# A change to a kernel

A Trainium2 kernel in raw Bass. Each change is traced through the code before it is run; then its result is given, and at the end why.

## The inputs

From the reference program:

~~~python
kernel_name = 'mk_recurrent_d1_jaxref_r4_e008f3'
_drawn_inputs = setup_inputs
def setup_inputs(seed: int=0):
    np.random.seed(seed)
    _w = jnp.asarray
    def _L0_attn_setup():
        import jax, jax.numpy as jnp
        import numpy as np
        D_MODEL = 256
        N_STATE = 256
        def _ssm_scan(A, B_x):
            a = jnp.broadcast_to(A, B_x.shape)
            def combine(c1, c2):
                a1, b1 = c1
                a2, b2 = c2
                return (a1 * a2, a2 * b1 + b2)
            _, h = jax.lax.associative_scan(combine, (a, B_x), axis=1)
            return h
        key = jax.random.key(seed)
        k_x, k_A, k_Bw, k_Bb, k_Cw, k_Cb = jax.random.split(key, 6)
        x = jax.random.normal(k_x, (8, 512, D_MODEL), dtype=jnp.float32)
        log_A = jax.random.normal(k_A, (N_STATE,), dtype=jnp.float32) * 0.1 - 1.0
        bnd_B = 1.0 / np.sqrt(D_MODEL)
        B_w = jax.random.uniform(k_Bw, (N_STATE, D_MODEL), minval=-bnd_B, maxval=bnd_B, dtype=jnp.float32)
        B_b = jax.random.uniform(k_Bb, (N_STATE,), minval=-bnd_B, maxval=bnd_B, dtype=jnp.float32)
        bnd_C = 1.0 / np.sqrt(N_STATE)
        C_w = jax.random.uniform(k_Cw, (D_MODEL, N_STATE), minval=-bnd_C, maxval=bnd_C, dtype=jnp.float32)
        C_b = jax.random.uniform(k_Cb, (D_MODEL,), minval=-bnd_C, maxval=bnd_C, dtype=jnp.float32)
        return {'x': x, 'log_A': log_A, 'B_w': B_w, 'B_b': B_b, 'C_w': C_w, 'C_b': C_b}
    _L0_attn_in = _L0_attn_setup()
    def _L0_ffn_setup():
        import jax, jax.numpy as jnp
        import numpy as np
        B, S, H, I, E, TOP_K = (1, 512, 256, 512, 8, 2)
        key = jax.random.key(seed)
        ks = jax.random.split(key, 6)
        x = jax.random.normal(ks[0], (B, S, H), dtype=jnp.float32)
        Wr = jax.random.normal(ks[1], (H, E), dtype=jnp.float32) * (1.0 / np.sqrt(H))
        br = jnp.zeros((E,), dtype=jnp.float32)
        W1 = jax.random.normal(ks[2], (E, H, I), dtype=jnp.float32) * (1.0 / np.sqrt(H))
        W3 = jax.random.normal(ks[3], (E, H, I), dtype=jnp.float32) * (1.0 / np.sqrt(H))
        W2 = jax.random.normal(ks[4], (E, I, H), dtype=jnp.float32) * (1.0 / np.sqrt(I))
        return {'x': x, 'Wr': Wr, 'br': br, 'W1': W1, 'W3': W3, 'W2': W2}
    _L0_ffn_in = _L0_ffn_setup()
    _d = {'L0_attn_x': _L0_attn_in['x'], 'L0_attn_log_A': _L0_attn_in['log_A'], 'L0_attn_B_w': _L0_attn_in['B_w'], 'L0_attn_B_b': _L0_attn_in['B_b'], 'L0_attn_C_w': _L0_attn_in['C_w'], 'L0_attn_C_b': _L0_attn_in['C_b'], 'L0_ffn_Wr': _L0_ffn_in['Wr'], 'L0_ffn_br': _L0_ffn_in['br'], 'L0_ffn_W1': _L0_ffn_in['W1'], 'L0_ffn_W3': _L0_ffn_in['W3'], 'L0_ffn_W2': _L0_ffn_in['W2']}
    _x0 = _d['L0_attn_x']
    _d['L0_attn_x'] = jax.random.normal(jax.random.fold_in(jax.random.key(seed), 1), (8, 1024, 256), dtype=_x0.dtype)
    del _x0
    return _d
def setup_inputs(seed=0):
    import zlib
    import numpy as np
    out = dict(_drawn_inputs(seed))
    spreads = {'L0_ffn_br': (0.0, 0.293)}
    factors = {'L0_attn_log_A': 64.0, 'L0_attn_B_b': 8.0, 'L0_attn_C_b': 6.491}
    for name, (base, spread) in spreads.items():
        noise = np.random.default_rng([zlib.crc32(name.encode()), seed]).standard_normal(out[name].shape)
        drawn = base * np.exp(spread * noise) if base else spread * noise
        out[name] = jnp.asarray(drawn.astype(out[name].dtype))
    for name, factor in factors.items():
        out[name] = (out[name] * factor).astype(out[name].dtype)
    return out
~~~

## The kernel

This version passes the check below. Parts that the changes do not touch are left out, as marked.

~~~python
from contextlib import ExitStack, contextmanager
import concourse.bass as bass
from concourse import mybir
P = 128
BATCH, SEQ, D = 8, 1024, 256
E, I = 8, 512
N_STATE = 256
EPS = 1e-5
T = BATCH * SEQ
TILES = T // P
CT = 4
CHUNKS = TILES // CT
CW = CT * P
KD = D // P
ROW = D + 2
KI = I // P
KN = N_STATE // P
TW = 2 * P
EXP_TILES = 2 * T // TW + E - 1
SLOT_TILES = EXP_TILES * TW // P
SLOTS = SLOT_TILES * P
PAIRS = 2 * TILES
W_COLS = 2 * KD * I + KI * D
W3_AT, W2_AT = KD * I, 2 * KD * I
W_PARTS = ((0, KD * I), (W3_AT, KD * I), (W2_AT, KI * D))
LO_AT = W2_AT
LN_GROUPS = ((0, 1), (1, 2)) + tuple((c, c + 2) for c in range(2, CHUNKS, 2))
LN_GROUP = [n for n, (a, b) in enumerate(LN_GROUPS) for c in range(a, b)]
XN_HOME = CHUNKS - 2
SECOND_USE = CHUNKS - 4
LOADS_FIRST = 8
DVE_TILES = [(0,) if c % 2 == 0 or c == CHUNKS - 1 else () for c in range(CHUNKS)]
POOL_TILES = [(1,) if c % 2 == 0 or c == CHUNKS - 1 else (0, 1) for c in range(CHUNKS)]
ACT_TILES = (2, 3)
DVE_DONE = [sum(1 for t in DVE_TILES[:c + 1] if t) for c in range(CHUNKS)]
Q = 32
LOWEST = -3.0e38
XG_RING, Y_RING, OH_RING = 4, 2, 3
CB_ROWS = (0, 32)
S_BANKS = ((0, 1), (2, 3), (4, 6), (5, 7))
ZERO_PARTS = 4
BX_ORDER = (2, 3, 4, 5, 0, 1, *range(6, CHUNKS))
BX_EARLY, BX_BEFORE, BX_AFTER = 4, 9, 12
BX_BESIDE = (5, 6, 7, 9, 10, 11, 13, 14)
EARLY_BANKS = (5, 7)
BATCH_TILES = 4
BATCHES = TILES // BATCH_TILES
@contextmanager
def loop(eng, start, end, step):
    with eng.Fori(0, (end - start) // step) as n:
        yield n * step + start
def build(nc, x, log_A, B_w, B_b, C_w, C_b, Wr, br, W1, W3, W2, out):
    f32, f32r, bf16, i32 = mybir.dt.float32, mybir.dt.float32r, mybir.dt.bfloat16, mybir.dt.int32
    ALU, ACT, AX = mybir.AluOpType, mybir.ActivationFunctionType, mybir.AxisListType
    x_v = x.rearrange("b (j p) d -> p (b j) d", p=P)
    out_v = out.rearrange("b (j p) d -> p (b j) d", p=P)
    xn_rows = nc.dram_tensor("xn_rows", [T + TW, ROW], f32).ap()
    xn_v = xn_rows[0:T, 0:D].rearrange("(j p) d -> p j d", p=P)
    weights_v = xn_rows[0:T, D:ROW].rearrange("(j p) k -> p j k", p=P)
    y_rows = nc.dram_tensor("y_rows", [T + TW, D], f32).ap()
    y_v = y_rows[0:T, :].rearrange("(j p) d -> p j d", p=P)
    ctx = ExitStack()
    with ctx:
        def sb(name, shape, dt, where=ctx):
            return where.enter_context(nc.sbuf_tensor(name, shape, dt))
        def sem(name):
            return ctx.enter_context(nc.semaphore(name))
        x_sb = sb("x_sb", [P, TILES, D], f32)
# ... lines 69 to 95 left out
            hbuf = sb("hbuf", [P, KI * TW], f32, mid)
            hh = sb("hh", [P, 2, KI * TW], f32r, mid)
            hl = sb("hl", [P, 2, KI * TW], f32r, mid)
            y_sb = sb("y_sb", [P, Y_RING, 2, D], f32, mid)
            y_low = sb("y_low", [P, 2, D], f32, mid)
            w_slot = sb("w_slot", [P, SLOT_TILES], f32, mid)
        with ExitStack() as tail:
            pick = sb("pick", [P, P], f32r, tail)
            Cb_rows = sb("Cb_rows", [P, 2 * D], f32r, tail)
            Cb_hi = sb("Cb_hi", [P, D], f32r, tail)
            Cw_raw = sb("Cw_raw", [P, KD, N_STATE], f32, tail)
            CwT = sb("CwT", [P, KN * D], f32, tail)
            Cb_raw = sb("Cb_raw", [P, D], f32, tail)
            pad_to_weights = sb("pad_to_weights", [P, W_COLS - 2 * KN * D - 4 * D - P], f32, tail)
            yy = sb("yy", [P, CHUNKS, CT * D], f32, tail)
        del pad_to_weights
        def xn_of(c):
            home = c - SECOND_USE if SECOND_USE <= c < XN_HOME else c
            part = h_sb[:, home * CT * D:(home + 1) * CT * D] if c < XN_HOME else scratch[:, (c - XN_HOME) * CT * D:(c - XN_HOME + 1) * CT * D]
            return part.rearrange("p (t d) -> p t d", t=CT)
        def wait_home(eng, c):
            if c == SECOND_USE:
                eng.wait_ge(xn_stored[0], 32)
                eng.wait_ge(xnT_psum, XN_HOME - SECOND_USE)
        zeros = xnT[:, 2, 0, 0:ROW]
        tab = [h_sb[:, SECOND_USE * CT * D + n * 512:SECOND_USE * CT * D + (n + 1) * 512] for n in range(4)]
        cursor = [(BATCH - 1) * KN * SEQ]
        def late(cols, dt=f32):
            at = cursor[0]
            cursor[0] += cols
            assert cursor[0] <= BATCH * KN * SEQ
            v = h_sb[:, at:at + cols]
            return v if dt == f32 else v.bitcast(dt)
        Bw_raw = xnT[:, CHUNKS - 1, 0, :].rearrange("p (k d) -> p k d", k=KN)
        root, newton = xnT[:, CHUNKS - 1, 1, 0:TILES], xnT[:, CHUNKS - 1, 1, TILES:3 * TILES]
        before = late(P)
# ... lines 132 to 146 left out
        logitsT = late(2 * CW)
        def one_hot_places(flat, tiles, cols):
            return flat[:, 0:tiles * 2 * cols].rearrange("p (n c k) -> p n c k", n=tiles, k=2)
        edge_L = one_hot_places(logitsT[:, 0:CW].bitcast(bf16), 2, P)
# ... lines 151 to 162 left out
        bank = [ctx.enter_context(nc.psum_tensor(f"bank{n}", [P, 512], f32)) for n in range(8)]
# ... lines 164 to 194 left out
        gate_psum, up_psum, silu_ready, h_ready = sem("gate_psum"), sem("up_psum"), sem("silu_ready"), sem("h_ready")
# ... lines 196 to 199 left out
        scan_done = sem("scan_done")
        c_loaded, rows_cleared, CwT_psum = sem("c_loaded"), sem("rows_cleared"), sem("CwT_psum")
        CwT_ready, Cb_hi_ready, Cb_ready = sem("CwT_ready"), sem("Cb_hi_ready"), sem("Cb_ready")
        y_loaded = [sem(f"y_loaded{c}") for c in range(CHUNKS)]
        s_psum = sem("s_psum")
        g_ready, u_ready, out_ready = sem("g_ready"), sem("u_ready"), sem("out_ready")
        out_stored = sem("out_stored")
        def h_half(g0, q):
            return h_sb[:, bass.ds(g0 * SEQ, KN * SEQ)].rearrange("p (m s) -> p m s", m=KN)[:, :, q * CW:(q + 1) * CW]
        def wait_apart(eng, semaphore, value):
            eng.wait_ge(semaphore, value)
            eng.sem_inc(waits_passed, 1)
        def w_part(n, low):
            at, cols = W_PARTS[n]
            if n == 2:
                return W_sb[:, 2 * at:2 * (at + cols)].rearrange("p (k s d) -> p k s d", k=KI, s=2)[:, :, low, :]
            return W_sb[:, low * LO_AT + at:low * LO_AT + at + cols]
        def raw_part(n):
            at, cols = W_PARTS[n]
            return raw[:, at:at + cols].rearrange("p (k d) -> p k d", k=KI) if n == 2 else raw[:, at:at + cols]
        block = ctx.enter_context(nc.Block())
        @block.sync
        def _(eng):
            def wait_xn(c):
                eng.wait_ge(xn_dve_ready, DVE_DONE[c])
                eng.wait_ge(xn_pool_ready, c + 1)
                eng.wait_ge(xn_act_ready, c + 1)
            def load_x(c):
                eng.dma_start(x_sb[:, c * CT:(c + 1) * CT, :], x_v[:, c * CT:(c + 1) * CT, :]).then_inc(x_loaded[c], 16)
            def store_xn(c):
                wait_xn(c)
                eng.dma_start(xn_v[:, c * CT:(c + 1) * CT, :], xn_of(c)).then_inc(xn_stored[c // 2], 16)
            for c in range(LOADS_FIRST):
                load_x(c)
            for c in range(CHUNKS):
                store_xn(c)
                if c + LOADS_FIRST < CHUNKS:
                    load_x(c + LOADS_FIRST)
            W_v = (W1.rearrange("e (k p) i -> p e k i", p=P), W3.rearrange("e (k p) i -> p e k i", p=P),
                   W2.rearrange("e (k p) d -> p e k d", p=P))
            def zero_rows():
                eng.wait_ge(zeros_ready, 1)
                for n in range(ZERO_PARTS):
                    j = TILES // ZERO_PARTS
                    eng.dma_start(y_v[:, n * j:(n + 1) * j, :], zeros[:, 0:D].unsqueeze(1).broadcast_to([P, j, D])).then_inc(rows_zeroed, 16)
                for rows in (xn_rows, y_rows):
                    cols = rows.shape[1]
                    eng.dma_start(rows[T:T + TW, :].rearrange("(t p) d -> p t d", p=P),
                                  zeros[:, 0:cols].unsqueeze(1).broadcast_to([P, 2, cols])).then_inc(rows_zeroed, 16)
            zero_rows()
            eng.wait_ge(bx_psum, 2 * (BX_ORDER.index(1) + 1))
            for e in range(E):
                for n, (at, cols) in enumerate(W_PARTS):
                    if e:
                        eng.wait_ge(w_low[n], e)
                    elif n == 2:
                        eng.wait_ge(rows_zeroed, 16 * (ZERO_PARTS + 2))
                    k = W_v[n].shape[2]
                    eng.dma_start(raw[:, at:at + cols].rearrange("p (k i) -> p k i", k=k), W_v[n][:, e, :, :]).then_inc(raw_loaded[n], 16)
            for n in range(3):
                eng.wait_ge(w_low[n], E)
            eng.dma_start(Cw_raw[:, :, :], C_w.rearrange("(k p) n -> p k n", p=P)).then_inc(c_loaded, 16)
            for row in CB_ROWS:
                eng.dma_start(Cb_raw[row:row + 1, :], C_b.rearrange("(a n) -> a n", a=1)).then_inc(c_loaded, 16)
            eng.wait_ge(tile_done, EXP_TILES)
            for q in range(Y_RING):
                eng.wait_ge(y_stored[q], 32 * len(range(q, EXP_TILES, Y_RING)))
            for c in range(CHUNKS):
                eng.dma_start(yy[:, c, :].rearrange("p (t d) -> p t d", t=CT), y_v[:, c * CT:(c + 1) * CT, :]).then_inc(y_loaded[c], 16)
            for c in range(CHUNKS - 1):
                eng.wait_ge(out_ready, 2 * c + 2)
                eng.dma_start(out_v[:, c * CT:(c + 1) * CT, :], x_sb[:, c * CT:(c + 1) * CT, :]).then_inc(out_stored, 16)
            for n in range(2):
                at = (CHUNKS - 1) * CT + n * CT // 2
                eng.wait_ge(out_ready, 2 * CHUNKS - 1 + n)
                eng.dma_start(out_v[:, at:at + CT // 2, :], x_sb[:, at:at + CT // 2, :]).then_inc(out_stored, 16)
            eng.wait_ge(out_stored, 16 * (CHUNKS + 1))
        @block.gpsimd
        def _(eng):
            done = [0]
            def link(ins):
                done[0] += 1
                ins.then_inc(pool_step, 1)
                eng.wait_ge(pool_step, done[0])
            for m in (ident, before, edge_step):
                eng.memset(m[:, :], 0.0 if m is ident else 1.0).then_inc(pool_step, 1)
            eng.memset(before_bf, 1.0).then_inc(pool_step, 1)
            eng.memset(ones, 1.0)
# ... lines 288 to 295 left out
            done[0] += 4
            eng.wait_ge(pool_step, done[0])
            eng.affine_select(out=ident[:, :], in_=ident[:, :], compare_op=ALU.not_equal, fill=1.0, base=0,
                              pattern=[[-1, P]], channel_multiplier=1)
# ... lines 300 to 325 left out
            link(eng.tensor_scalar(token_step, cum, float(P), -1.0, ALU.mult, ALU.add))
            eng.tensor_tensor(token_step, token_step, trash, ALU.subtract).then_inc(token_step_ready, 1)
            def gather(i):
                for t in range(2):
                    eng.indirect_dma_start(out=xg[:, i % XG_RING, t, :], out_offset=None, in_=xn_rows,
                                           in_offset=bass.IndirectOffsetOnAxis(ap=token_idx[:, 2 * i + t:2 * i + t + 1], axis=0))\
                       .then_inc(xg_loaded[i % XG_RING], 16)
            def scatter(i):
                wait_apart(eng, y_ready, i + 1)
                if i:
                    eng.wait_ge(y_stored[(i - 1) % Y_RING], 32 * ((i - 1) // Y_RING + 1))
                for t in range(2):
                    eng.indirect_dma_start(out=y_rows,
                                           out_offset=bass.IndirectOffsetOnAxis(ap=token_idx[:, 2 * i + t:2 * i + t + 1], axis=0),
                                           in_=y_sb[:, i % Y_RING, t, :], in_offset=None, bounds_check=T + TW - 1, oob_is_err=True,
                                           compute_op=ALU.add)\
                       .then_inc(y_stored[i % Y_RING], 16)
# ... lines 343 to 356 left out
        def _(eng):
            eng.dma_start(Bw_raw, B_w.rearrange("(k p) d -> p k d", p=P)).then_inc(bw_loaded, 16)
            eng.dma_start(Wr_sb[:, :, :], Wr.rearrange("(k p) e -> p k e", p=P)).then_inc(small_loaded, 16)
            eng.dma_start(A_sb[:, :], log_A.rearrange("(m p) -> p m", p=P), allow_slow_non_contiguous=True).then_inc(small_loaded, 16)
            eng.dma_start(Bb_sb[:, :], B_b.rearrange("(m p) -> p m", p=P), allow_slow_non_contiguous=True).then_inc(small_loaded, 16)
            eng.dma_start(br_sb[:, :], br.rearrange("(a e) -> a e", a=1).broadcast_to([P, E])).then_inc(small_loaded, 16)
            def keep_xnT(c):
                eng.wait_ge(xnT_psum, c + 1)
                for k in range(KD):
                    last = eng.activation(xnT[:, c, k, :], bank[c % 2 * 2 + k][:, :], ACT.Copy)
                last.then_inc(xnT_ready, 1)
            def keep_logits(g):
                eng.wait_ge(router_done, g + 1)
                if g >= 2:
                    eng.wait_ge(logits_psum, g - 1)
                eng.activation(logitsT[:, g % 2 * CW:(g % 2 + 1) * CW], ps_logitsT[:, :], ACT.Copy).then_inc(logitsT_ready, 1)
            def take_root(n):
                a, b = LN_GROUPS[n]
                eng.wait_ge(meanvar_ready, n + 1)
                eng.activation(root[:, a * CT:b * CT].rearrange("p (c t) -> p c t", t=CT), meanvar[:, a:b, :, 1], ACT.Sqrt,
                               bias=eps_sb[:, :]).then_inc(root_ready, 1)
            def scale_xn(c):
                eng.wait_ge(rstd_ready, LN_GROUP[c] + 1)
                wait_home(eng, c)
                for t in ACT_TILES:
                    last = eng.activation(xn_of(c)[:, t, :], x_sb[:, c * CT + t, :], ACT.Identity,
                                          scale=rstd[:, c, t:t + 1], bias=shift[:, c, t:t + 1])
                last.then_inc(xn_act_ready, 1)
# ... lines 385 to 389 left out
            eng.wait_ge(BwT_psum, 1)
            eng.activation(BwT[:, :, :], bank[5][:, :].rearrange("p (k n) -> p k n", k=KD), ACT.Copy).then_inc(BwT_ready, 1)
            eng.wait_ge(small_loaded, 64)
            eng.activation(Wr_q[:, :, 0:E], Wr_sb[:, :, :], ACT.Copy).then_inc(Wr_ready, 1)
            def keep_bx(pos, m):
                c = BX_ORDER[pos]
                eng.wait_ge(bx_psum, 2 * pos + m + 1)
                if c % 2 == 0 and m == 0 and c < SECOND_USE:
                    eng.wait_ge(xn_stored[c // 2], 32)
                    if c < XN_HOME - SECOND_USE:
                        eng.wait_ge(xn_stored[(c + SECOND_USE) // 2], 32)
                b = EARLY_BANKS[m] if pos < BX_EARLY else 2 * (pos % 2) + m
                eng.activation(h_half(c // 2 * 2, c % 2)[:, m, :], bank[b][:, :], ACT.Identity,
                               bias=Bb_sb[:, m:m + 1]).then_inc(bx_ready, 1)
# ... lines 404 to 417 left out
            for pos in range(BX_EARLY, BX_BEFORE):
# ... lines 419 to 421 left out
                if pos == BX_EARLY + 2:
                    eng.activation(A_sb[:, :], A_sb[:, :], ACT.Sigmoid).then_inc(A_ready, 1)
                    eng.wait_ge(weights_ready, 1)
                    eng.dma_start(weights_v, weights[:, :, :], allow_slow_non_contiguous=True).then_inc(w_stored, 16)
                for m in range(KN):
                    keep_bx(pos, m)
# ... lines 428 to 430 left out
            def high(n):
                eng.activation(w_part(n, 0), raw_part(n), ACT.Copy).then_inc(w_high[n], 1)
            def next_expert(i):
                return eng.value_load(new_expert[0:1, bass.ds(i, 1)], min_val=0, max_val=E - 1)
            def high_if(e, n):
                with eng.If(e > 0):
                    eng.wait_ge(raw_loaded[n], e * 16 + 16)
                    high(n)
# ... lines 439 to 448 left out
            def x_high(i):
                eng.wait_ge(xT_psum, i + 1)
                eng.activation(xh[:, :], ps_xT[:, :], ACT.Copy).then_inc(xh_ready, 1)
            def silu(i, n):
                if not isinstance(i, int) or i:
                    eng.wait_ge(hl_ready, 2 * i + (n - 1))
                eng.wait_ge(gate_psum, 2 * i + (n + 1))
                eng.activation(hbuf[:, n * 512:(n + 1) * 512], ps_gate[n][:, :], ACT.Silu).then_inc(silu_ready, 1)
            def h_high(i, r, n):
                eng.wait_ge(h_ready, 2 * i + (n + 1))
                eng.activation(hh[:, r, n * 512:(n + 1) * 512], hbuf[:, n * 512:(n + 1) * 512], ACT.Copy).then_inc(hh_ready, 1)
            def keep_y_low(i):
                eng.wait_ge(slot_weighed, i + 1)
                for t in range(2):
                    eng.activation(y_low[:, t, :], ps_y[t][:, D:2 * D], ACT.Identity, scale=w_slot[:, bass.ds(2 * i + t, 1)]).then_inc(y_low_ready, 1)
            def keep_C():
                eng.wait_ge(c_loaded, 48)
                eng.activation(Cb_hi[CB_ROWS[1]:CB_ROWS[1] + 1, :], Cb_raw[CB_ROWS[1]:CB_ROWS[1] + 1, :], ACT.Copy).then_inc(Cb_hi_ready, 1)
                eng.wait_ge(rows_cleared, 1)
                for n in range(2):
                    eng.activation(Cb_rows[0:1, n * D:(n + 1) * D], Cb_raw[0:1, :], ACT.Copy).then_inc(Cb_ready, 1)
                eng.wait_ge(CwT_psum, 1)
                eng.activation(CwT[:, :], bank[6][:, :], ACT.Copy).then_inc(CwT_ready, 1)
            def expert_step(i, r, y=True, gate=True, xT=True):
                if y:
                    e = next_expert(i)
                if xT:
                    e_next = next_expert(i + 2)
                if y:
                    eng.wait_ge(tile_done, i)
                    keep_y_low(i - 1)
                    high_if(e, 2)
                if not gate:
                    keep_C()
                    return
                for n in range(2):
                    silu(i + 1, n)
                if xT:
                    high_if(e_next, 0)
                h_high(i + 1, 1 - r, 0)
                if xT:
                    x_high(i + 2)
                    high_if(e_next, 1)
                h_high(i + 1, 1 - r, 1)
            x_high(0)
            expert_step(-1, 1, y=False)
            expert_step(0, 0, y=False)
            for i in range(1, 3):
                expert_step(i, i % 2)
            with loop(eng, 3, EXP_TILES - 2, 2) as i0:
                for n in range(2):
                    expert_step(i0 + n, (n + 1) % 2)
            last = EXP_TILES - 1
            expert_step(last - 1, 1, xT=False)
            expert_step(last, 0, gate=False, xT=False)
            eng.wait_ge(tile_done, EXP_TILES)
            keep_y_low(last)
            for c in range(CHUNKS):
                eng.wait_ge(y_loaded[c], 16)
                eng.activation(yy[:, c, :], yy[:, c, :], ACT.Silu).then_inc(g_ready, 1)
        @block.vector
        def _(eng):
            done = [0]
            def link(ins, between=lambda: None):
                done[0] += 1
                ins.then_inc(dve_step, 1)
                between()
                eng.wait_ge(dve_step, done[0])
            def tiles(v):
                return v.rearrange("p (j e) -> p j e", e=E)
            def per_tile(v):
                return v.unsqueeze(2).broadcast_to([P, v.shape[1], E])
            def per_expert(v, n=TILES):
                return v.unsqueeze(1).broadcast_to([P, n, E])
            br_tiles = br_sb[:, :].unsqueeze(1).broadcast_to([P, CT * 4, E]).rearrange("p (c t) e -> p c t e", c=4)
            def take_logits(g):
                eng.wait_ge(logits_psum, g + 1)
                eng.tensor_tensor(tiles(tab[0])[:, g * 4 * CT:(g + 1) * 4 * CT, :].rearrange("p (c t) e -> p c t e", c=4),
                                  ps_logits[:, :].rearrange("p (t c q) -> p c t q", t=CT, c=4)[:, :, :, 0:E],
                                  br_tiles, ALU.add).then_inc(logits_taken, 1)
            def moments(c, between):
                eng.wait_ge(x_loaded[c], 16)
                for t in range(CT):
                    last = eng.bn_stats(stats[:, c % 4, t, :], x_sb[:, c * CT + t, :])
                last.then_inc(stats_ready, 1)
                between()
                wait_apart(eng, stats_ready, c + 1)
                for t in range(CT):
                    last = eng.bn_aggr(meanvar[:, c, t, :], stats[:, c % 4, t, :])
                return last
            def invert_root(n, a, b, between):
                mean, var = meanvar[:, a:b, :, 0], meanvar[:, a:b, :, 1]
                r0, t0, t1 = (v[:, at + a * CT:at + b * CT].rearrange("p (c t) -> p c t", t=CT)
                              for v, at in ((root, 0), (newton, 0), (newton, TILES)))
                r = rstd[:, a:b, :]
                eng.wait_ge(root_ready, n + 1)
                link(eng.reciprocal(r0, r0), between)
                link(eng.scalar_tensor_tensor(out=t0, in0=var, scalar=EPS, in1=r0, op0=ALU.add, op1=ALU.mult), between)
                link(eng.scalar_tensor_tensor(out=t1, in0=t0, scalar=-0.5, in1=r0, op0=ALU.mult, op1=ALU.mult), between)
                link(eng.scalar_tensor_tensor(out=r, in0=t1, scalar=1.5, in1=r0, op0=ALU.add, op1=ALU.mult), between)
                eng.scalar_tensor_tensor(out=shift[:, a:b, :], in0=mean, scalar=-1.0, in1=r, op0=ALU.mult, op1=ALU.mult).then_inc(rstd_ready, 1)
            scaled, can_scale = [0], [0]
            def scale_one():
                while scaled[0] < can_scale[0] and not DVE_TILES[scaled[0]]:
                    scaled[0] += 1
                if scaled[0] < can_scale[0]:
                    c = scaled[0]
                    wait_home(eng, c)
                    for t in DVE_TILES[c]:
                        last = eng.tensor_scalar(xn_of(c)[:, t, :], x_sb[:, c * CT + t, :], meanvar[:, c, t, 0:1], rstd[:, c, t:t + 1],
                                                 ALU.subtract, ALU.mult)
                    last.then_inc(xn_dve_ready, 1)
                    scaled[0] += 1
            def finish_group(n):
                invert_root(n, *LN_GROUPS[n], scale_one)
                wait_apart(eng, rstd_ready, n + 1)
                can_scale[0] = LN_GROUPS[n][1]
# ... lines 566 to 627 left out
            def halves(value, value_i, part, lo, hi):
                link(eng.tensor_copy(value_i, value))
                link(eng.tensor_single_scalar(part, value_i, P - 1, ALU.bitwise_and))
                link(eng.tensor_copy(lo, part))
                link(eng.tensor_single_scalar(part, value_i, 7, ALU.logical_shift_right))
                link(eng.tensor_copy(hi, part))
# ... lines 634 to 637 left out
            def one_hots(out, index, tiles, cols):
                iota = iota_two[:, 0:2 * cols].rearrange("p (c k) -> p c k", k=2).unsqueeze(1).broadcast_to([P, tiles, cols, 2])
                two = index.rearrange("p (n k) -> p n k", k=2).unsqueeze(2).broadcast_to([P, tiles, cols, 2])
                return eng.tensor_tensor(out, iota, two, ALU.is_equal)
            def batch(b):
                r, at = b % OH_RING, slice(b * 2 * BATCH_TILES, (b + 1) * 2 * BATCH_TILES)
                if b >= OH_RING:
                    eng.wait_ge(onehot_used, b - OH_RING + 1)
                def compare_hi():
                    one_hots(R_ring[r], slot_hi[:, at], BATCH_TILES, SLOT_TILES)
                link(one_hots(L_ring[r], slot_lo[:, at], BATCH_TILES, P), compare_hi)
                flat = L_ring[r].rearrange("p n c k -> p (n c k)")
                eng.tensor_scalar(flat, flat, token_val, None, ALU.mult).then_inc(onehot_ready, 1)
            def edge_tiles():
                one_hots(edge_R, edge_hi, 2, SLOT_TILES)
# ... lines 653 to 671 left out
            link(eng.tensor_tensor(val, val, trash, ALU.add))
            eng.tensor_tensor(token_idx[:, :], t0, val, ALU.add).then_inc(tables_ready, 1)
            eng.tensor_scalar(choice_of[:, :], second, 1.0, None, ALU.is_ge).then_inc(choice_ready, 1)
            def low(n):
                eng.tensor_tensor(w_part(n, 1), raw_part(n), w_part(n, 0).bitcast(f32), ALU.subtract).then_inc(w_low[n], 1)
            def next_expert(i):
                return eng.value_load(new_expert[0:1, bass.ds(i, 1)], min_val=0, max_val=E - 1)
            def low_if(e, n):
                with eng.If(e > 0):
                    eng.wait_ge(w_high[n], e + 1)
                    low(n)
            def x_low(i, q):
                eng.wait_ge(xh_ready, i + 1)
                eng.tensor_tensor(xl[:, :], ps_xT[:, :], xh[:, :].bitcast(f32), ALU.subtract).then_inc(xl_ready, 1)
                for t in range(2):
                    at = bass.ds(2 * i + t, 1)
                    last = eng.scalar_tensor_tensor(out=w_slot[:, at], in0=xg[:, q, t, D + 1:D + 2], scalar=choice_of[:, at],
                                                    in1=xg[:, q, t, D:D + 1], op0=ALU.mult, op1=ALU.add)
                last.then_inc(slot_weighed, 1)
            def mul_up(i, n):
                eng.wait_ge(silu_ready, 2 * i + (n + 1))
                eng.wait_ge(up_psum, 2 * i + (n + 1))
                half = hbuf[:, n * 512:(n + 1) * 512]
                eng.tensor_tensor(half, half, ps_up[n][:, :], ALU.mult).then_inc(h_ready, 1)
            def h_low(i, r, n):
                cols = slice(n * 512, (n + 1) * 512)
                eng.wait_ge(hh_ready, 2 * i + (n + 1))
                eng.tensor_tensor(hl[:, r, cols], hbuf[:, cols], hh[:, r, cols].bitcast(f32), ALU.subtract).then_inc(hl_ready, 1)
            def add_y(i, r, stored):
                for t in range(2):
                    eng.wait_ge(y_low_ready, 2 * i + (t + 1))
                    if stored is not None and t == 0:
                        eng.wait_ge(y_stored[r], stored)
                    last = eng.scalar_tensor_tensor(out=y_sb[:, r, t, :], in0=ps_y[t][:, 0:D], scalar=w_slot[:, bass.ds(2 * i + t, 1)],
                                                    in1=y_low[:, t, :], op0=ALU.mult, op1=ALU.add)
                last.then_inc(y_ready, 1)
            def expert_step(i, n, stored=None, w2=True, gate=True, xT=True):
                r = n % 2
                if w2:
                    add_y(i - 1, 1 - r, stored)
                    low_if(next_expert(i), 2)
                if not gate:
                    return
                if xT:
                    e_next = next_expert(i + 2)
                mul_up(i + 1, 0)
                if xT:
                    low_if(e_next, 0)
                mul_up(i + 1, 1)
                if xT:
                    x_low(i + 2, (n + 2) % XG_RING)
                h_low(i + 1, 1 - r, 0)
                if xT:
                    low_if(e_next, 1)
                h_low(i + 1, 1 - r, 1)
# ... lines 727 to 736 left out
            def step_and_scan(i0, n, **how):
                expert_step(i0 + n, n, **how)
                h_b = h_sb[:, bass.ds(i0 * (KN * SEQ // 4), KN * SEQ)]
                at = n * CW
                if n % 2:
                    eng.wait_ge(scan_done, i0 + n)
                eng.tensor_tensor_scan(h_b[:, at:at + CW], A_sb[:, n // 2:n // 2 + 1].broadcast_to([P, CW]),
                                       h_b[:, at:at + CW], h_b[:, at - 1:at] if n % 2 else 0.0,
                                       ALU.mult, ALU.add).then_inc(scan_done, 1)
            for n in range(4):
                step_and_scan(0, n, w2=n > 0, stored=32 if n == 3 else None)
            with loop(eng, 4, 4 * BATCH, 4) as i0:
                for n in range(4):
                    step_and_scan(i0, n, stored=i0 * 16 + (n - 1) // 2 * 32)
            with loop(eng, 4 * BATCH, EXP_TILES - 3, 4) as i0:
                for n in range(4):
                    expert_step(i0 + n, n, i0 * 16 + (n - 1) // 2 * 32)
            last = EXP_TILES - 1
            expert_step(last - 2, 0, 16 * (last - 2) - 32)
            expert_step(last - 1, 1, 16 * (last - 2), xT=False)
            eng.memset(pick[:, :].bitcast(f32), 0.0).then_inc(dve_step, 1)
            eng.memset(Cb_rows[:, :].bitcast(f32), 0.0).then_inc(rows_cleared, 1)
            done[0] += 1
            eng.wait_ge(dve_step, done[0])
            for row in CB_ROWS:
                eng.memset(pick[row:row + 1, :].bitcast(f32), 1.0).then_inc(Cb_ready, 1)
            expert_step(last, 0, 16 * (last - 2), gate=False, xT=False)
            add_y(last, 0, 16 * last)
            low = slice(CB_ROWS[1], CB_ROWS[1] + 1)
            eng.wait_ge(rows_cleared, 1)
            eng.wait_ge(Cb_hi_ready, 1)
            for n in range(2):
                eng.tensor_tensor(Cb_rows[low, n * D:(n + 1) * D], Cb_raw[low, :], Cb_hi[low, :].bitcast(f32), ALU.subtract).then_inc(Cb_ready, 1)
            def apply(c):
                eng.wait_ge(g_ready, c + 1)
                for n, b in enumerate(S_BANKS[c % len(S_BANKS)]):
                    two = yy[:, c, n * 512:(n + 1) * 512]
                    eng.wait_ge(s_psum, 2 * c + n + 1)
                    eng.tensor_tensor(two, two, bank[b][:, :], ALU.mult).then_inc(u_ready, 1)
            def add_x(c, n):
                eng.wait_ge(u_ready, 2 * c + n + 1)
                x_g = x_sb[:, c * CT + n * CT // 2:c * CT + (n + 1) * CT // 2, :].rearrange("p t d -> p (t d)")
                eng.tensor_tensor(x_g, yy[:, c, n * 512:(n + 1) * 512], x_g, ALU.add).then_inc(out_ready, 1)
            for c in range(CHUNKS):
                apply(c)
                if c:
                    for n in range(2):
                        add_x(c - 1, n)
            for n in range(2):
                add_x(CHUNKS - 1, n)
        @block.tensor
        def _(eng):
            eng.wait_ge(consts_ready, 1)
            eng.wait_ge(bw_loaded, 16)
            for k in range(KD):
                for n in range(KN):
                    last = eng.transpose(bank[5][:, (k * KN + n) * P:(k * KN + n + 1) * P], Bw_raw[:, n, k * P:(k + 1) * P], ident[:, :])
            last.then_inc(BwT_psum, 1)
            def transpose_xn(c):
                eng.wait_ge(xn_dve_ready, DVE_DONE[c])
                eng.wait_ge(xn_pool_ready, c + 1)
                eng.wait_ge(xn_act_ready, c + 1)
                if c >= 2:
                    eng.wait_ge(xnT_ready, c - 1)
                for k in range(KD):
                    for t in range(CT):
                        last = eng.transpose(bank[c % 2 * 2 + k][:, t * P:(t + 1) * P], xn_of(c)[:, t, k * P:(k + 1) * P], ident[:, :])
                last.then_inc(xnT_psum, 1)
            def router(g):
                eng.wait_ge(xnT_ready, 4 * g + 4)
                if g:
                    eng.wait_ge(logitsT_ready, g)
                else:
                    eng.wait_ge(Wr_ready, 1)
                for k in range(KD):
                    for q in range(4):
                        last = eng.matmul(ps_logitsT[q * Q:(q + 1) * Q, :], Wr_q[:, k, :], xnT[:, 4 * g + q, k, :],
                                          start=k == 0, stop=k == KD - 1)
                last.then_inc(router_done, 1)
            def transpose_logits(g):
                eng.wait_ge(logitsT_ready, g + 1)
                if g:
                    eng.wait_ge(logits_taken, g)
                for t in range(CT):
                    at = g % 2 * CW + t * P
                    last = eng.transpose(ps_logits[:, t * P:(t + 1) * P], logitsT[:, at:at + P], ident[:, :])
                last.then_inc(logits_psum, 1)
# ... lines 824 to 838 left out
            def make_bx(pos, between=lambda n: None):
                for m in range(KN):
                    bx_half(pos, m, between)
            def rank(part, a, b):
                eng.wait_ge(top2_ready, part + 1)
                eng.wait_ge(bx_ready, 2 * BX_EARLY)
                eng.matmul(ps_rank[:, a * E:b * E], before_bf, chosen[:, a * E:b * E], start=True, stop=True)
                eng.matmul(ps_count[:, a * E:b * E], ones_bf, chosen[:, a * E:b * E], start=True, stop=True).then_inc(rank_psum, 1)
            for c in range(CHUNKS):
                transpose_xn(c)
# ... lines 849 to 875 left out
            def cumulate():
                eng.wait_ge(hist_ready, 1)
                eng.matmul(ps_cum[:, 0:SLOT_TILES], before, hist, start=True, stop=False)
                eng.matmul(ps_cum[:, 0:SLOT_TILES], ident[:, :], hist, start=False, stop=True)
                eng.matmul(ps_cum[:, SLOT_TILES:2 * SLOT_TILES], ones, hist, start=True, stop=True).then_inc(cum_psum, 1)
            def invert(b):
                eng.wait_ge(onehot_ready, b + 1)
                for n in range(BATCH_TILES):
                    for k in range(2):
                        last = eng.matmul(ps_val[:, k * SLOT_TILES:(k + 1) * SLOT_TILES], L_ring[b % OH_RING][:, n, :, k],
                                          R_ring[b % OH_RING][:, n, :, k], start=False, stop=False)
                last.then_inc(onehot_used, 1)
            for pos in range(BX_BEFORE, BX_AFTER):
                def some_batches(n):
                    at, of = (pos - BX_BEFORE) * KN * KD + n, (BX_AFTER - BX_BEFORE) * KN * KD
                    for b in range(at * BATCHES // of, (at + 1) * BATCHES // of):
                        invert(b)
                        if b == 0:
                            cumulate()
                make_bx(pos, between=some_batches)
            eng.matmul(ps_val[:, 0:2 * SLOT_TILES], zero_bf[:, 0:P], zero_bf[:, :], start=False, stop=True).then_inc(table_psum, 1)
            for pos in range(BX_AFTER, CHUNKS):
                make_bx(pos)
            def transpose_x(r, loaded):
                eng.wait_ge(xg_loaded[r], loaded)
                for k in range(KD):
                    for t in range(2):
                        last = eng.transpose(ps_xT[:, k * TW + t * P:k * TW + (t + 1) * P], xg[:, r, t, k * P:(k + 1) * P], ident[:, :])
                last.then_inc(xT_psum, 1)
            def product(o, w_at, done):
                for m in range(KI):
                    part = o[m // 2][:, m % 2 * TW:(m % 2 + 1) * TW]
                    for k in range(KD):
                        at = w_at + k * I + m * P
                        high, low = W_sb[:, at:at + P], W_sb[:, LO_AT + at:LO_AT + at + P]
                        x_h, x_l = xh[:, k * TW:(k + 1) * TW], xl[:, k * TW:(k + 1) * TW]
                        eng.matmul(part, high, x_h, start=k == 0, stop=False)
                        eng.matmul(part, low, x_h, start=False, stop=False)
                        last = eng.matmul(part, high, x_l, start=False, stop=k == KD - 1)
                    if m % 2:
                        last.then_inc(done, 1)
            def gate(i, first=False):
                if not first:
                    eng.wait_ge(silu_ready, 2 * i)
                eng.wait_ge(xl_ready, i + 1)
                product(ps_gate, 0, gate_psum)
            def up(i, first=False):
                if not first:
                    eng.wait_ge(h_ready, 2 * i)
                    eng.wait_ge(hl_ready, 2 * i)
                product(ps_up, W3_AT, up_psum)
            def down(i, r, first=False, last=False):
                if last:
                    eng.wait_ge(hl_ready, 2 * i + 2)
                    eng.wait_ge(w_low[2], E)
                else:
                    eng.wait_ge(h_ready, 2 * i + 3)
                if not first:
                    eng.wait_ge(y_ready, i)
                for t in range(2):
                    for k in range(KI):
                        at = 2 * (W2_AT + k * D)
                        h_h, h_l = (h[:, r, k * TW + t * P:k * TW + (t + 1) * P] for h in (hh, hl))
                        eng.matmul(ps_y[t][:, :], h_h, W_sb[:, at:at + 2 * D], start=k == 0, stop=False)
                        last = eng.matmul(ps_y[t][:, 0:D], h_l, W_sb[:, at:at + D], start=False, stop=k == KI - 1)
                last.then_inc(tile_done, 1)
            def transpose_C():
                eng.wait_ge(c_loaded, 48)
                for m in range(KN):
                    for k in range(KD):
                        last = eng.transpose(bank[6][:, m * D + k * P:m * D + (k + 1) * P], Cw_raw[:, k, m * P:(m + 1) * P], ident[:, :])
                last.then_inc(CwT_psum, 1)
# ... lines 948 to 956 left out
            with loop(eng, 1, EXP_TILES - 2, XG_RING) as i0:
                for n in range(XG_RING):
                    i = i0 + n
                    gate(i + 1)
                    up(i + 1)
                    transpose_x((n + 3) % XG_RING, i0 * 8 - 8 + (32 if n == 0 else 64))
                    down(i, (n + 1) % 2)
            gate(EXP_TILES - 1)
            up(EXP_TILES - 1)
            down(EXP_TILES - 2, 1)
            transpose_C()
            down(EXP_TILES - 1, 0, last=True)
            eng.wait_ge(scan_done, 4 * BATCH)
            eng.wait_ge(CwT_ready, 1)
            eng.wait_ge(Cb_ready, 6)
            def states_out(c):
                h_g = h_half(c // 2 * 2, c % 2)
                for n, b in enumerate(S_BANKS[c % len(S_BANKS)]):
                    if c >= len(S_BANKS):
                        eng.wait_ge(u_ready, 2 * (c - len(S_BANKS)) + n + 1)
                    eng.matmul(bank[b][:, :], pick[:, :], Cb_rows[:, :], start=True, stop=False)
                    for t in range(2 * n, 2 * n + 2):
                        o = bank[b][:, (t % 2) * D:(t % 2 + 1) * D]
                        for m in range(KN):
                            last = eng.matmul(o, h_g[:, m, t * P:(t + 1) * P], CwT[:, m * D:(m + 1) * D],
                                              start=False, stop=t % 2 == 1 and m == KN - 1)
                    last.then_inc(s_psum, 1)
            for c in range(CHUNKS):
                if c == 2:
                    eng.wait_ge(y_ready, EXP_TILES)
                states_out(c)
_INS = ["L0_attn_x", "L0_attn_log_A", "L0_attn_B_w", "L0_attn_B_b", "L0_attn_C_w", "L0_attn_C_b",
        "L0_ffn_Wr", "L0_ffn_br", "L0_ffn_W1", "L0_ffn_W3", "L0_ffn_W2"]
def kernel(**inputs):
    import numpy as np
    import concourse.bacc as bacc
    from concourse.bass_utils import run_bass_kernel_spmd
    nc = bacc.Bacc("TRN2", target_bir_lowering=False, num_devices=1)
    arrays, args = {}, []
    for name in _INS:
        a = np.ascontiguousarray(inputs[name])
        arrays[name] = a
        args.append(nc.dram_tensor(name, a.shape, mybir.dt.from_np(a.dtype), kind="ExternalInput").ap())
    out = nc.dram_tensor("out", [BATCH, SEQ, D], mybir.dt.float32, kind="ExternalOutput").ap()
# ... lines 1001 to 1003 left out
~~~

## The check

Each version is built for the chip and then run in the instruction-level simulator with its race detector on. The run must end, and the outputs must be finite and agree with the reference within bounds. A version can fail by a data race, a semaphore race, a deadlock, NaN or inf, wrong values, a read of memory that it has not written, or a refusal by the build. The simulator fills memory that was never written with NaN and refuses most reads of bytes that still belong to an earlier tile.

## Change 1, to the kernel above

~~~diff
--- before.py
+++ after.py
@@ -37,6 +37,7 @@
 LOWEST = -3.0e38
 XG_RING, Y_RING, OH_RING = 4, 2, 3
 CB_ROWS = (0, 32)
+LAST_PARTS = ((0, 2 * D, 5), (2 * D, D, 7), (3 * D, D, 0))
 S_BANKS = ((0, 1), (2, 3), (4, 6), (5, 7))
 ZERO_PARTS = 4
 BX_ORDER = (2, 3, 4, 5, 0, 1, *range(6, CHUNKS))
@@ -102,11 +103,10 @@
         with ExitStack() as tail:
             pick = sb("pick", [P, P], f32r, tail)
             Cb_rows = sb("Cb_rows", [P, 2 * D], f32r, tail)
-            Cb_hi = sb("Cb_hi", [P, D], f32r, tail)
+            Cb_raw = sb("Cb_raw", [P, D], f32, tail)
             Cw_raw = sb("Cw_raw", [P, KD, N_STATE], f32, tail)
             CwT = sb("CwT", [P, KN * D], f32, tail)
-            Cb_raw = sb("Cb_raw", [P, D], f32, tail)
-            pad_to_weights = sb("pad_to_weights", [P, W_COLS - 2 * KN * D - 4 * D - P], f32, tail)
+            pad_to_weights = sb("pad_to_weights", [P, W_COLS - 2 * KN * D - 3 * D - P], f32, tail)
             yy = sb("yy", [P, CHUNKS, CT * D], f32, tail)
         del pad_to_weights
         def xn_of(c):
@@ -256,7 +256,7 @@
                         eng.wait_ge(rows_zeroed, 16 * (ZERO_PARTS + 2))
                     k = W_v[n].shape[2]
                     eng.dma_start(raw[:, at:at + cols].rearrange("p (k i) -> p k i", k=k), W_v[n][:, e, :, :]).then_inc(raw_loaded[n], 16)
-            for n in range(3):
+            for n in range(2):
                 eng.wait_ge(w_low[n], E)
             eng.dma_start(Cw_raw[:, :, :], C_w.rearrange("(k p) n -> p k n", p=P)).then_inc(c_loaded, 16)
             for row in CB_ROWS:
@@ -269,11 +269,11 @@
             for c in range(CHUNKS - 1):
                 eng.wait_ge(out_ready, 2 * c + 2)
                 eng.dma_start(out_v[:, c * CT:(c + 1) * CT, :], x_sb[:, c * CT:(c + 1) * CT, :]).then_inc(out_stored, 16)
-            for n in range(2):
-                at = (CHUNKS - 1) * CT + n * CT // 2
+            for n, (at, cols, b) in enumerate(LAST_PARTS):
+                j = (CHUNKS - 1) * CT + at // D
                 eng.wait_ge(out_ready, 2 * CHUNKS - 1 + n)
-                eng.dma_start(out_v[:, at:at + CT // 2, :], x_sb[:, at:at + CT // 2, :]).then_inc(out_stored, 16)
-            eng.wait_ge(out_stored, 16 * (CHUNKS + 1))
+                eng.dma_start(out_v[:, j:j + cols // D, :], x_sb[:, j:j + cols // D, :]).then_inc(out_stored, 16)
+            eng.wait_ge(out_stored, 16 * (CHUNKS - 1 + len(LAST_PARTS)))
         @block.gpsimd
         def _(eng):
             done = [0]
@@ -463,8 +463,8 @@
                     eng.activation(y_low[:, t, :], ps_y[t][:, D:2 * D], ACT.Identity, scale=w_slot[:, bass.ds(2 * i + t, 1)]).then_inc(y_low_ready, 1)
             def keep_C():
                 eng.wait_ge(c_loaded, 48)
-                eng.activation(Cb_hi[CB_ROWS[1]:CB_ROWS[1] + 1, :], Cb_raw[CB_ROWS[1]:CB_ROWS[1] + 1, :], ACT.Copy).then_inc(Cb_hi_ready, 1)
                 eng.wait_ge(rows_cleared, 1)
+                eng.activation(Cb_rows[CB_ROWS[1]:CB_ROWS[1] + 1, 0:D], Cb_raw[CB_ROWS[1]:CB_ROWS[1] + 1, :], ACT.Copy).then_inc(Cb_hi_ready, 1)
                 for n in range(2):
                     eng.activation(Cb_rows[0:1, n * D:(n + 1) * D], Cb_raw[0:1, :], ACT.Copy).then_inc(Cb_ready, 1)
                 eng.wait_ge(CwT_psum, 1)
@@ -479,7 +479,6 @@
                     keep_y_low(i - 1)
                     high_if(e, 2)
                 if not gate:
-                    keep_C()
                     return
                 for n in range(2):
                     silu(i + 1, n)
@@ -500,6 +499,7 @@
                     expert_step(i0 + n, (n + 1) % 2)
             last = EXP_TILES - 1
             expert_step(last - 1, 1, xT=False)
+            keep_C()
             expert_step(last, 0, gate=False, xT=False)
             eng.wait_ge(tile_done, EXP_TILES)
             keep_y_low(last)
@@ -753,37 +753,41 @@
                     expert_step(i0 + n, n, i0 * 16 + (n - 1) // 2 * 32)
             last = EXP_TILES - 1
             expert_step(last - 2, 0, 16 * (last - 2) - 32)
-            expert_step(last - 1, 1, 16 * (last - 2), xT=False)
             eng.memset(pick[:, :].bitcast(f32), 0.0).then_inc(dve_step, 1)
             eng.memset(Cb_rows[:, :].bitcast(f32), 0.0).then_inc(rows_cleared, 1)
             done[0] += 1
             eng.wait_ge(dve_step, done[0])
             for row in CB_ROWS:
                 eng.memset(pick[row:row + 1, :].bitcast(f32), 1.0).then_inc(Cb_ready, 1)
+            expert_step(last - 1, 1, 16 * (last - 2), xT=False)
+            low_row = slice(CB_ROWS[1], CB_ROWS[1] + 1)
+            eng.wait_ge(Cb_hi_ready, 1)
+            link(eng.tensor_tensor(Cb_rows[low_row, D:2 * D], Cb_raw[low_row, :], Cb_rows[low_row, 0:D].bitcast(f32), ALU.subtract))
+            eng.tensor_tensor(Cb_rows[low_row, 0:D], Cb_raw[low_row, :], Cb_rows[low_row, 0:D].bitcast(f32), ALU.subtract).then_inc(Cb_ready, 1)
             expert_step(last, 0, 16 * (last - 2), gate=False, xT=False)
             add_y(last, 0, 16 * last)
-            low = slice(CB_ROWS[1], CB_ROWS[1] + 1)
-            eng.wait_ge(rows_cleared, 1)
-            eng.wait_ge(Cb_hi_ready, 1)
-            for n in range(2):
-                eng.tensor_tensor(Cb_rows[low, n * D:(n + 1) * D], Cb_raw[low, :], Cb_hi[low, :].bitcast(f32), ALU.subtract).then_inc(Cb_ready, 1)
-            def apply(c):
+            def apply(c, at, cols, b, done):
+                two = yy[:, c, at:at + cols]
+                eng.wait_ge(s_psum, done)
+                eng.tensor_tensor(two, two, bank[b][:, 0:cols], ALU.mult).then_inc(u_ready, 1)
+            def add_x(c, at, cols, done):
+                eng.wait_ge(u_ready, done)
+                x_g = x_sb[:, c * CT:(c + 1) * CT, :].rearrange("p t d -> p (t d)")[:, at:at + cols]
+                eng.tensor_tensor(x_g, yy[:, c, at:at + cols], x_g, ALU.add).then_inc(out_ready, 1)
+            for c in range(CHUNKS - 1):
                 eng.wait_ge(g_ready, c + 1)
-                for n, b in enumerate(S_BANKS[c % len(S_BANKS)]):
-                    two = yy[:, c, n * 512:(n + 1) * 512]
-                    eng.wait_ge(s_psum, 2 * c + n + 1)
-                    eng.tensor_tensor(two, two, bank[b][:, :], ALU.mult).then_inc(u_ready, 1)
-            def add_x(c, n):
-                eng.wait_ge(u_ready, 2 * c + n + 1)
-                x_g = x_sb[:, c * CT + n * CT // 2:c * CT + (n + 1) * CT // 2, :].rearrange("p t d -> p (t d)")
-                eng.tensor_tensor(x_g, yy[:, c, n * 512:(n + 1) * 512], x_g, ALU.add).then_inc(out_ready, 1)
-            for c in range(CHUNKS):
-                apply(c)
+                apply(c, 0, 512, S_BANKS[c % 4][0], 2 * c + 1)
                 if c:
-                    for n in range(2):
-                        add_x(c - 1, n)
-            for n in range(2):
-                add_x(CHUNKS - 1, n)
+                    add_x(c - 1, 512, 512, 2 * c)
+                apply(c, 512, 512, S_BANKS[c % 4][1], 2 * c + 2)
+                add_x(c, 0, 512, 2 * c + 1)
+            c = CHUNKS - 1
+            eng.wait_ge(g_ready, CHUNKS)
+            for n, (at, cols, b) in enumerate(LAST_PARTS):
+                apply(c, at, cols, b, 2 * c + 1 + n)
+                if n == 0:
+                    add_x(c - 1, 512, 512, 2 * c)
+                add_x(c, at, cols, 2 * c + 1 + n)
         @block.tensor
         def _(eng):
             eng.wait_ge(consts_ready, 1)
@@ -963,26 +967,30 @@
                     down(i, (n + 1) % 2)
             gate(EXP_TILES - 1)
             up(EXP_TILES - 1)
+            transpose_C()
             down(EXP_TILES - 2, 1)
-            transpose_C()
-            down(EXP_TILES - 1, 0, last=True)
+            def states_out(c):
+                h_g = h_half(c // 2 * 2, c % 2)
+                last_chunk = c == CHUNKS - 1
+                for n, (at, cols, b) in enumerate(LAST_PARTS if last_chunk else ((0, 2 * D, S_BANKS[c % 4][0]), (2 * D, 2 * D, S_BANKS[c % 4][1]))):
+                    if c >= len(S_BANKS):
+                        reused = CHUNKS - len(S_BANKS) if n == 2 else c - len(S_BANKS)
+                        eng.wait_ge(u_ready, 2 * reused + n % 2 + 1)
+                    eng.matmul(bank[b][:, 0:cols], pick[:, :], Cb_rows[:, 0:cols], start=True, stop=False)
+                    for t in range(at // D, (at + cols) // D):
+                        o = bank[b][:, t * D - at:(t + 1) * D - at]
+                        for m in range(KN):
+                            last = eng.matmul(o, h_g[:, m, t * P:(t + 1) * P], CwT[:, m * D:(m + 1) * D],
+                                              start=False, stop=(t + 1) * D == at + cols and m == KN - 1)
+                    last.then_inc(s_psum, 1)
             eng.wait_ge(scan_done, 4 * BATCH)
             eng.wait_ge(CwT_ready, 1)
-            eng.wait_ge(Cb_ready, 6)
-            def states_out(c):
-                h_g = h_half(c // 2 * 2, c % 2)
-                for n, b in enumerate(S_BANKS[c % len(S_BANKS)]):
-                    if c >= len(S_BANKS):
-                        eng.wait_ge(u_ready, 2 * (c - len(S_BANKS)) + n + 1)
-                    eng.matmul(bank[b][:, :], pick[:, :], Cb_rows[:, :], start=True, stop=False)
-                    for t in range(2 * n, 2 * n + 2):
-                        o = bank[b][:, (t % 2) * D:(t % 2 + 1) * D]
-                        for m in range(KN):
-                            last = eng.matmul(o, h_g[:, m, t * P:(t + 1) * P], CwT[:, m * D:(m + 1) * D],
-                                              start=False, stop=t % 2 == 1 and m == KN - 1)
-                    last.then_inc(s_psum, 1)
-            for c in range(CHUNKS):
-                if c == 2:
+            eng.wait_ge(Cb_ready, 5)
+            eng.wait_ge(silu_ready, 2 * EXP_TILES)
+            states_out(0)
+            down(EXP_TILES - 1, 0, last=True)
+            for c in range(1, CHUNKS):
+                if c == 3:
                     eng.wait_ge(y_ready, EXP_TILES)
                 states_out(c)
 _INS = ["L0_attn_x", "L0_attn_log_A", "L0_attn_B_w", "L0_attn_B_b", "L0_attn_C_w", "L0_attn_C_b",
~~~

### Trace

1. Hunks in order.
- Constants: new `LAST_PARTS`, giving (column, width, bank) for chunk 15: (0,512,5), (512,256,7), (768,256,0).
- `tail` pool: `Cb_hi` removed, `Cb_raw` moved into its place, pad enlarged by D columns.
- sync: waits `w_low[0]`, `w_low[1]` only before the C loads; chunk 15 leaves in three stores; final `out_stored` count.
- scalar: the high half of C_b goes to `Cb_rows[32, 0:D]` after `rows_cleared`; `keep_C` runs before `expert_step(last)`.
- vector: memsets of `pick`/`Cb_rows` before `expert_step(last - 1)`; low halves before `expert_step(last)`; `apply`/`add_x` take column ranges and interleave.
- tensor: `transpose_C` (bank 6) before `down(69)`; `states_out(0)` (banks 0, 1) before `down(70)`; `Cb_ready` 5; `y_ready` wait at c == 3.

2. Layout. W_COLS = 2·2·512 + 4·256 = 3072. Old `tail`: `pick` 0–128, `Cb_rows` 128–640, `Cb_hi` 640–896, `Cw_raw` 896–1408, `CwT` 1408–1920, `Cb_raw` 1920–2176, pad to 3072. New: `Cb_raw` 640–896, `Cw_raw` 896–1408, `CwT` 1408–1920, pad 3072 − 1024 − 768 − 128 = 1152, which ends at 3072 again. `yy` does not move. The allocation of `raw` is left out; the pad's name and the old `w_low` waits place it under these columns.

3. Does dropping `w_low[2]` expose raw bytes? `W_PARTS` puts part 2 at 2048–3072. Old `Cb_raw` reached 2176, inside part 2; the new live buffers end at 1920, inside parts 0 and 1. So `w_low[0]` and `w_low[1]` at 8 cover them: `low(n)` is the last reader of `raw_part(n)`, after `high(n)` through `w_high[n]`. Closed.

4. Do the earlier memsets hit raw bytes still being read? EXP_TILES = 64 + 7 = 71, last = 70. `expert_step(68)` runs `low_if(next_expert(70), 0)` and `(…, 1)`, the final uses of parts 0 and 1. `expert_step(69)` touches part 2 only. The memsets write 0–640 after step 68 on the same vector queue. The Trainium skill's VectorE page says a next op does not start until the pipe empties; besides, vector's last `h_low` of step 68 waits `hh_ready` 140, which scalar raises only after `h_ready` 140, from `mul_up(69, 1)`, and vector issued that after `low(0)`. The scalar reads of parts 0 and 1 precede through `w_high`. Closed.

5. Could `transpose_C` before `down(69)` deadlock? It waits `c_loaded` 48. Sync reaches those loads after issuing raw (7, 2), which needs `w_low[2]` ≥ 7, and after `w_low[0]`, `w_low[1]` ≥ 8. The latter come from vector step 68 at the latest. Expert 7 starts at tile 70 at the latest and expert 6 at 69, so `w_low[2]` ≥ 7 comes at the latest from vector step 69. That follows `add_y(68)`, which needs `keep_y_low(68)` and `tile_done` ≥ 69, that is, `down(68)`, the loop's last. Nothing there needs `down(69)`. No cycle.

6. Scalar: `keep_C` follows step 69. It waits `c_loaded`, `rows_cleared` (vector, before step 69) and `CwT_psum` (tensor, before `down(69)`). Vector waits `Cb_hi_ready` after step 69, when every `hh` and `silu` of tile 70 has been supplied by scalar step 69. Tensor then does `down(69)` (`h_ready` 141, `y_ready` 69), waits `CwT_ready`, `Cb_ready` and `silu_ready` 142, does `states_out(0)`, and waits in `down(70)` for `w_low[2]` 8 and `y_ready` 70. Those come from vector step 70, which needs `keep_y_low(69)` after `tile_done` 70 = `down(69)`. All are available.

7. `Cb_ready`: two `pick` rows, two scalar writes of row 0, one vector write: 5, the full total. The first subtraction signals `dve_step` through `link`; the runtime loops make no `link` calls, so `done[0]` still matches. Vector waits for it before the second op overwrites `Cb_rows[32, 0:D]`. Does the second op read the high part intact? The first writes only D:2D, so yes; the in-place op is elementwise. Both inputs start at partition 32. The dropped `rows_cleared` wait on vector follows from `Cb_hi_ready`, because scalar waits `rows_cleared` first. `Cb_raw` is loaded, through the same chain. Row 0 high plus row 32 low restores C_b.

8. Banks. The names' map (`ps_gate`, `ps_up`, `ps_y`, `ps_xT`) is left out. In the passing code `transpose_C` wrote bank 6 after `down(69)` with no wait for readers of `ps_y`, so bank 6 is not `ps_y`. If it is `ps_xT`, `gate(70)` has waited `xl_ready` 71, after both readers. Moving it ahead of `down(69)` loses only `h_ready` 141, which matters only if bank 6 held the first half of `ps_up`.

9. Is `states_out(0)` in banks 0, 1 safe before `down(70)`? `silu_ready` 142 says every gate product was read. Should these be up banks instead, `Cb_ready` 5 also follows vector's `mul_up(70, …)` of step 69. Banks 2, 3 come after `down(70)`, which waits `hl_ready` 142, later than both `mul_up(70)`. Bank 6 at c = 2 is freed by `CwT_ready`. Bank 4 at c = 2 no longer waits for `y_ready` 71: does `ps_y` use it? The pairs (4, 6), (5, 7) with 6 excluded suggest `ps_y` = (5, 7), which c = 3 guards, but the lines are unseen.

10. Tail counts. Vector for c in 0..14: `u_ready` reaches 2c+1 and 2c+2; `add_x(c-1, 512, …, 2c)` waits the second apply of c−1. First trips: `out_ready` 1 (c=0 first half), 2 (c=0 second), 3, 4. At c = 7 the count goes 14, 15. At c = 14 it ends at 29; then `add_x(14, 512)` gives 30, and chunk 15 gives 31, 32, 33. Sync waits 2c+2 up to 30, then 31, 32, 33. Stores cover tiles 60–61, 62, 63; `out_stored` is 16·18, from 15 + 3 stores.

11. Tensor at c = 15: `s_psum` 31, 32, 33 match `2 * c + 1 + n`. Bank 5 waits `u_ready` 23 and bank 7 waits 24, both from chunk 11. Bank 0 waits 2·12 + 0 + 1 = 25, its chunk-12 read. For n = 1, t = 2 and `o` is 0:256; for n = 2, t = 3 and `o` is 0:256. Each group opens with `start=True` over its exact columns in its own bank, which the PSUM page asks of a group's first matmul.

12. Names: `low_row` is new and `low` stays a function; `done` as a parameter shadows the list only inside `apply` and `add_x`. `yy` is loaded before `g_ready`.

13. No printed line shows a fault. The riskiest access is the early write of banks 0 and 1 in `states_out(0)`, closed by `eng.wait_ge(silu_ready, 2 * EXP_TILES)`; the remaining doubt is bank 4 at c = 2, a possible race if the unseen map gives it to `ps_y`. The forecast is a pass.

Verdict before the run: it passes the check (chance of passing: 86 in 100).

### Result

The version passed the check. It also gave the right result on a Trainium2 chip.

## Why change 1 passed

A near version failed with a data race:

~~~text
PsumBankConflict: PSUM bank conflict (core 0): DVE READ(bank7) and the earlier PE WRITE(bank7) both use PSUM bank 7, partitions 0-31, and nothing orders them: the earlier instruction is PE instruction #5381 and engine DVE is only synchronized with PE instructions through #5379.
Prior Instruction I-5538 :  PE Matmult out=[dt.float32@bank7_set+256:[[512, 128], [1, 256]]] in=[dt.float32@CwT_set+256:[[512, 128], [1, 256]], dt.float32@h_sb_set+16256:[[16384, 128], [1, 128]]] start_tensor_calc=False stop_tensor_calc=True tile_size=(128, 128) tile_position=(0, 0)  update:S[s_psum]++1
[cut]
~~~

From that version to this one (the hunks that bear on the fault; one other is left out):

~~~diff
--- before.py
+++ after.py
@@ -38,5 +38,5 @@
 XG_RING, Y_RING, OH_RING = 4, 2, 3
 CB_ROWS = (0, 32)
-LAST_PARTS = ((0, 2 * D), (2 * D, D), (3 * D, D))
+LAST_PARTS = ((0, 2 * D, 5), (2 * D, D, 7), (3 * D, D, 0))
 S_BANKS = ((0, 1), (2, 3), (4, 6), (5, 7))
 ZERO_PARTS = 4
@@ -767,9 +767,8 @@
             expert_step(last, 0, 16 * (last - 2), gate=False, xT=False)
             add_y(last, 0, 16 * last)
-            def apply(c, at, cols, done):
-                b = S_BANKS[c % len(S_BANKS)][at // 512]
+            def apply(c, at, cols, b, done):
                 two = yy[:, c, at:at + cols]
                 eng.wait_ge(s_psum, done)
-                eng.tensor_tensor(two, two, bank[b][:, at % 512:at % 512 + cols], ALU.mult).then_inc(u_ready, 1)
+                eng.tensor_tensor(two, two, bank[b][:, 0:cols], ALU.mult).then_inc(u_ready, 1)
             def add_x(c, at, cols, done):
                 eng.wait_ge(u_ready, done)
@@ -778,13 +777,13 @@
             for c in range(CHUNKS - 1):
                 eng.wait_ge(g_ready, c + 1)
-                apply(c, 0, 512, 2 * c + 1)
+                apply(c, 0, 512, S_BANKS[c % 4][0], 2 * c + 1)
                 if c:
                     add_x(c - 1, 512, 512, 2 * c)
-                apply(c, 512, 512, 2 * c + 2)
+                apply(c, 512, 512, S_BANKS[c % 4][1], 2 * c + 2)
                 add_x(c, 0, 512, 2 * c + 1)
             c = CHUNKS - 1
             eng.wait_ge(g_ready, CHUNKS)
-            for n, (at, cols) in enumerate(LAST_PARTS):
-                apply(c, at, cols, 2 * c + 1 + n)
+            for n, (at, cols, b) in enumerate(LAST_PARTS):
+                apply(c, at, cols, b, 2 * c + 1 + n)
                 if n == 0:
                     add_x(c - 1, 512, 512, 2 * c)
@@ -973,15 +972,16 @@
             def states_out(c):
                 h_g = h_half(c // 2 * 2, c % 2)
-                for n, b in enumerate(S_BANKS[c % len(S_BANKS)]):
+                last_chunk = c == CHUNKS - 1
+                for n, (at, cols, b) in enumerate(LAST_PARTS if last_chunk else ((0, 2 * D, S_BANKS[c % 4][0]), (2 * D, 2 * D, S_BANKS[c % 4][1]))):
                     if c >= len(S_BANKS):
-                        eng.wait_ge(u_ready, 2 * (c - len(S_BANKS)) + n + 1)
-                    eng.matmul(bank[b][:, :], pick[:, :], Cb_rows[:, :], start=True, stop=False)
-                    for t in range(2 * n, 2 * n + 2):
-                        o = bank[b][:, (t % 2) * D:(t % 2 + 1) * D]
+                        reused = CHUNKS - len(S_BANKS) if n == 2 else c - len(S_BANKS)
+                        eng.wait_ge(u_ready, 2 * reused + n % 2 + 1)
+                    eng.matmul(bank[b][:, 0:cols], pick[:, :], Cb_rows[:, 0:cols], start=True, stop=False)
+                    for t in range(at // D, (at + cols) // D):
+                        o = bank[b][:, t * D - at:(t + 1) * D - at]
                         for m in range(KN):
                             last = eng.matmul(o, h_g[:, m, t * P:(t + 1) * P], CwT[:, m * D:(m + 1) * D],
-                                              start=False, stop=t % 2 == 1 and m == KN - 1)
-                        if t % 2 or (c, n) == (CHUNKS - 1, 1):
-                            last.then_inc(s_psum, 1)
+                                              start=False, stop=(t + 1) * D == at + cols and m == KN - 1)
+                    last.then_inc(s_psum, 1)
             eng.wait_ge(scan_done, 4 * BATCH)
             eng.wait_ge(CwT_ready, 1)
~~~

The easiest place to break is chunk 15's split into three signalled parts. Vector may multiply a part as soon as its `last.then_inc(s_psum, 1)` fires, while tensor continues with the next part.

In the near version, parts two and three both lay in bank 7, at columns 0:256 and 256:512. The message names PE #5381, a matmul into `bank7_set+256`, against a vector read of bank 7, with DVE synchronized only through #5379. That is likely the last matmul of part two, so two matmuls of part three remained unordered. Disjoint columns do not help: the PSUM page says two engines collide by bank and 32-partition quadrant, and the message applies that rule.

`LAST_PARTS = ((0, 2 * D, 5), (2 * D, D, 7), (3 * D, D, 0))` gives part three bank 0. Its reuse is ordered by `reused = CHUNKS - len(S_BANKS) if n == 2 else c - len(S_BANKS)`: for n = 2, tensor waits `u_ready` 2·12 + 0 + 1 = 25, the multiply that read bank 0 in chunk 12. Parts one and two wait for 23 and 24, chunk 11's reads of banks 5 and 7. Vector reads `bank[b][:, 0:cols]`, matching the rebased output `t * D - at`.

The trace in hindsight. The forecast was right. Step 11 decided it with 23, 24 and 25, but justified separate banks only by the `start=True` group, not by the collision that the near version met; step 13 ranked banks 0 and 1 of chunk 0 riskier.

Step 8 is false in "loses only h_ready 141": the moved `transpose_C` also precedes the `y_ready` 69 wait of `down(69)`. Its "matters only if bank 6 held the first half of `ps_up`" is false too: `mul_up(70, 0)`, which gives `h_ready` 141, first waits `silu_ready` 141, so the lost wait also covered the read of the first half of `ps_gate`. Step 4 is false in "a next op does not start until the pipe empties": the VectorE page adds that an op not held starts earlier.

Steps 2, 5, 8 and 9 lean on left-out lines: the place of `raw`, the expert schedule and the bank names. The pass leaves no conflict reported on bank 4 at c = 2 in the checked run; `ps_y` = (5, 7) stays a guess.

To carry over. When a PSUM result is split so that another engine starts on its first part sooner, check that the part still being written lies in another bank, and that the borrowed bank's wait counts that bank's own last reader.
